# A change to a kernel

A Trainium2 kernel in Tile for eight cores. Each change is traced through the code before it is run; then its result is given, and at the end why.

## The inputs

From the reference program:

~~~python
kernel_name = 'mk_seq_preln_d1_jaxref_r4_5ad24f'
_drawn_inputs = setup_float32
def setup_float32(seed: int=0):
    np.random.seed(seed)
    _w = jnp.asarray
    def _L0_attn_setup():
        import jax, jax.numpy as jnp
        import numpy as np
        EMB = 256
        HEADS = 16
        key = jax.random.key(0)
        ks = jax.random.split(key, 6)
        s = 1.0 / np.sqrt(EMB)
        x = jax.random.normal(ks[0], (2, 512, EMB), dtype=jnp.float32)
        Wk = jax.random.normal(ks[1], (EMB, EMB), dtype=jnp.float32) * s
        Wq = jax.random.normal(ks[2], (EMB, EMB), dtype=jnp.float32) * s
        Wv = jax.random.normal(ks[3], (EMB, EMB), dtype=jnp.float32) * s
        Wo = jax.random.normal(ks[4], (EMB, EMB), dtype=jnp.float32) * s
        bo = jax.random.normal(ks[5], (EMB,), dtype=jnp.float32) * s
        return {'x': x, 'Wk': Wk, 'Wq': Wq, 'Wv': Wv, 'Wo': Wo, 'bo': bo}
    _L0_attn_in = _L0_attn_setup()
    def _L0_ffn_setup():
        import jax, jax.numpy as jnp
        import numpy as np
        B, T, D = (4, 512, 256)
        H, DH, E, SEL = (8, 64, 5, 2)
        def _topk_mask(logits, k):
            _, idx = jax.lax.top_k(logits, k)
            return jnp.sum(jax.nn.one_hot(idx, logits.shape[-1], dtype=logits.dtype), axis=-2)
        key = jax.random.key(0)
        ks = jax.random.split(key, 7)
        s = 0.02
        x = jax.random.normal(ks[0], (B, T, D), dtype=jnp.float32)
        Wq = jax.random.normal(ks[1], (D, H * DH), dtype=jnp.float32) * s
        Wk = jax.random.normal(ks[2], (D, H * DH), dtype=jnp.float32) * s
        Ws = jax.random.normal(ks[3], (D, H * E), dtype=jnp.float32) * s
        Wd = jax.random.normal(ks[4], (D, H * E), dtype=jnp.float32) * s
        Wv = jax.random.normal(ks[5], (E, D, DH), dtype=jnp.float32) * s
        Wo = jax.random.normal(ks[6], (E, DH, D), dtype=jnp.float32) * s
        return {'x': x, 'Wq': Wq, 'Wk': Wk, 'Ws': Ws, 'Wd': Wd, 'Wv': Wv, 'Wo': Wo}
    _L0_ffn_in = _L0_ffn_setup()
    _d = {'L0_attn_x': _L0_attn_in['x'], 'L0_attn_Wk': _L0_attn_in['Wk'], 'L0_attn_Wq': _L0_attn_in['Wq'], 'L0_attn_Wv': _L0_attn_in['Wv'], 'L0_attn_Wo': _L0_attn_in['Wo'], 'L0_attn_bo': _L0_attn_in['bo'], 'L0_ffn_Wq': _L0_ffn_in['Wq'], 'L0_ffn_Wk': _L0_ffn_in['Wk'], 'L0_ffn_Ws': _L0_ffn_in['Ws'], 'L0_ffn_Wd': _L0_ffn_in['Wd'], 'L0_ffn_Wv': _L0_ffn_in['Wv'], 'L0_ffn_Wo': _L0_ffn_in['Wo']}
    _x0 = _d['L0_attn_x']
    _d['L0_attn_x'] = jax.random.normal(jax.random.fold_in(jax.random.key(0), 1), (32, 512, 256), dtype=_x0.dtype)
    del _x0
    return _d
def setup_float32(seed=0):
    import zlib
    import numpy as np
    out = dict(_drawn_inputs(seed))
    spreads = {}
    factors = {'L0_attn_Wk': 2.908,
     'L0_attn_Wq': 2.859,
     'L0_ffn_Wq': 8.0,
     'L0_ffn_Wk': 8.0,
     'L0_ffn_Ws': 6.204,
     'L0_ffn_Wd': 5.668,
     'L0_ffn_Wv': 2.857,
     'L0_ffn_Wo': 2.765}
    for name, (base, spread) in spreads.items():
        noise = np.random.default_rng([zlib.crc32(name.encode()), seed]).standard_normal(out[name].shape)
        drawn = base * np.exp(spread * noise) if base else spread * noise
        out[name] = jnp.asarray(drawn.astype(out[name].dtype))
    for name, factor in factors.items():
        out[name] = (out[name] * factor).astype(out[name].dtype)
    return out
def setup_inputs():
    return {k: jnp.asarray(v).astype(jnp.bfloat16) for k, v in setup_float32(0).items()}
~~~

## The kernel

This version passes the check below.

~~~python
import concourse.tile as tile
import concourse.bass as bass
from concourse import mybir
from concourse.masks import make_identity
dt = mybir.dt
A = mybir.AluOpType
F = mybir.ActivationFunctionType
AX = mybir.AxisListType
BF = dt.bfloat16
FP = dt.float32
HF = dt.float16
NB = 4
LO, HI = 1e-30, 1e30
def input_shard_spec():
    return {}
def kernel(tc, ins, outs):
    nc = tc.nc
    x = ins["L0_attn_x"]
    out = outs[0]
    eps_ln = 1e-5
    from contextlib import ExitStack
    with ExitStack() as es:
        cst = es.enter_context(tc.sbuf_pool(name="cst", bufs=1))
        b2 = es.enter_context(tc.sbuf_pool(name="b2", bufs=2))
        b3 = es.enter_context(tc.sbuf_pool(name="b3", bufs=3))
        x4 = es.enter_context(tc.sbuf_pool(name="x4", bufs=3))
        pp = es.enter_context(tc.sbuf_pool(name="pp", bufs=6))
        psS = es.enter_context(tc.psum_pool(name="psS", bufs=3))
        psM = es.enter_context(tc.psum_pool(name="psM", bufs=2))
        pid = nc.sync.partition_id()
        xt = [cst.tile([128, 4, 256], BF, name=f"x{b}") for b in range(NB)]
        for b in range(1):
            nc.sync.dma_start(out=xt[b][:], in_=x[bass.ds(pid * NB + b, 1)].rearrange("o (p t) d -> p (o t) d", t=4))
        ident = cst.tile([128, 128], BF, name="ident")
        make_identity(nc, ident[:])
        identh = cst.tile([128, 128], HF, name="identh")
        wnat = {}
        natall = b3.tile([128, 2624], HF, name="PR")[:, 0:2048].bitcast(BF).rearrange("p (w c i) -> p w c i", w=4, c=2)
        for i, n in enumerate(["Wk", "Wq", "Wv", "Wo"]):
            wnat[n] = natall[:, i]
            eng = nc.scalar if i % 2 == 0 else nc.sync
            eng.dma_start(out=wnat[n], in_=ins["L0_attn_" + n][:].rearrange("(c p) i -> p c i", p=128))
        for b in range(1, NB):
            nc.sync.dma_start(out=xt[b][:], in_=x[bass.ds(pid * NB + b, 1)].rearrange("o (p t) d -> p (o t) d", t=4))
        bo = cst.tile([128, 256], BF, name="bo")
        nc.sync.dma_start(out=bo[:], in_=ins["L0_attn_bo"][:].unsqueeze(0).broadcast_to([128, 256]))
        wq2 = cst.tile([128, 2, 512], BF, name="wq2")
        nc.sync.dma_start(out=wq2[:], in_=ins["L0_ffn_Wq"][:].rearrange("(c p) n -> p c n", p=128))
        wk2 = cst.tile([128, 2, 512], BF, name="wk2")
        nc.sync.dma_start(out=wk2[:], in_=ins["L0_ffn_Wk"][:].rearrange("(c p) n -> p c n", p=128))
        wvg = cst.tile([128, 2, 400], BF, name="wvg")
        for c in range(2):
            nc.sync.dma_start(out=wvg[:, c, 0:320].rearrange("p (e k) -> p e k", e=5),
                              in_=ins["L0_ffn_Wv"][:, 128 * c:128 * c + 128, :].rearrange("e p k -> p e k"))
        nc.sync.dma_start(out=wvg[:, :, 320:360], in_=ins["L0_ffn_Ws"][:].rearrange("(c p) n -> p c n", p=128))
        nc.sync.dma_start(out=wvg[:, :, 360:400], in_=ins["L0_ffn_Wd"][:].rearrange("(c p) n -> p c n", p=128))
        wo2 = cst.tile([128, 3, 256], BF, name="wo2")
        nc.gpsimd.memset(wo2[:, 2, :], 0.0)
        wo2f = ins["L0_ffn_Wo"][:].rearrange("e k d -> (e k) d")
        nc.sync.dma_start(out=wo2[:, 0:2, :], in_=wo2f[0:256, :].rearrange("(c p) d -> p c d", p=128))
        nc.sync.dma_start(out=wo2[0:64, 2, :], in_=wo2f[256:320, :])
        mhalf = cst.tile([128, 4], FP, name="mhalf")
        nc.gpsimd.memset(mhalf[:], -0.5)
        V1 = [cst.tile([128, 4, 336], HF, name=f"V1_{i}") for i in range(2)]
        V2 = [cst.tile([128, 4, 8, 66], HF, name=f"V2_{i}") for i in range(3)]
        for i in range(2):
            nc.gpsimd.memset(V1[i][:, :, 0:288].rearrange("p t (h d) -> p t h d", d=18)[:, :, :, 16:18], 1.0)
            nc.gpsimd.memset(V1[i][:, :, 288:336], 1.0)
        for i in range(3):
            nc.gpsimd.memset(V2[i][:, :, :, 64:66], 1.0)
        G = cst.tile([128, 2 * NB], FP, name="G")
        ones1 = cst.tile([128, 1], BF, name="ones1")
        nc.gpsimd.memset(ones1[:], 1.0)
        SS = [cst.tile([128, 1344], HF, name=f"SS{i}") for i in range(2)]
        for i in range(2):
            nc.gpsimd.memset(SS[i][:, 1280:1344], 0.0)
        R1 = cst.tile([128, NB + 1, 64], FP, name="R1")
        R2 = cst.tile([128, NB + 1, 32], FP, name="R2")
        wT = {}
        pmask = cst.tile([128, 2], FP, name="pmask")
        st = [dict() for _ in range(NB)]
        from contextlib import nullcontext
        hp = nullcontext
        queue = {"D": [], "P": []}
        order = [0]
        def later(eng, chain, cost, fn, deadline=1000, ready=0):
            order[0] += 1
            queue[eng].append((deadline, order[0], chain, ready, cost, fn))
            queue[eng].sort(key=lambda q: q[:2])
        def pop(eng, now):
            seen = set()
            for q in queue[eng]:
                if q[2] not in seen and q[3] <= now:
                    queue[eng].remove(q)
                    q[5]()
                    return q[4]
                seen.add(q[2])
            return 0
        def pending(chain):
            return any(q[2] == chain for e in "DP" for q in queue[e])
        def flush(chain):
            while pending(chain):
                for e in "DP":
                    for q in [q for q in queue[e] if q[2] == chain]:
                        queue[e].remove(q)
                        q[5]()
        def ln_stats(src, n):
            bs = b3.tile([128, n, 6], FP, name=f"bs{n}")
            mv = b3.tile([128, n, 2], FP, name=f"mv{n}")
            for t in range(n):
                nc.vector.bn_stats(bs[:, t, :], src[t])
            for t in range(n):
                nc.vector.bn_aggr(mv[:, t, :], bs[:, t, :])
            ve = b3.tile([128, n], FP, name=f"ve{n}")
            nc.vector.tensor_scalar(ve[:], mv[:, :, 1], eps_ln, None, A.add)
            rs = b3.tile([128, n], FP, name=f"rs{n}")
            nc.gpsimd.tensor_tensor(rs[:], ve[:], mhalf[:, 0:n], A.pow)
            credit["P"] -= 0.25 * n
            return mv, rs
        def ln_apply(src, n, mv, rs, eng):
            xn = b2.tile([128, n, 256], HF, name=f"xn{n}")
            for t in range(n):
                eng.tensor_scalar(xn[:, t, :], src[t], mv[:, t, 0:1], rs[:, t:t + 1], A.subtract, A.mult)
            if eng is nc.gpsimd:
                credit["P"] -= 0.53 * n
            return xn
        credit = {"E": 0.0, "D": 0.0, "P": 0.0}
        def transpose_all(src, n, name):
            tp = psM.tile([128, 2, 128 * n], HF, name="m")
            for k in range(2):
                for t in range(n):
                    nc.tensor.transpose(tp[:, k, 128 * t:128 * t + 128], src[t][:, 128 * k:128 * k + 128], identh[:])
            d = b2.tile([128, 2, 128 * n], HF, name=name)
            with hp():
                nc.vector.tensor_copy(d[:], tp[:])
            return d
        def prep_first():
            def evac(eng, dst, src):
                if eng is nc.scalar:
                    nc.scalar.activation(dst, src, F.Copy)
                else:
                    eng.tensor_copy(dst, src)
            def wtrans(n, eng):
                tp = psM.tile([128, 2, 256], BF, name="m")
                for c in range(2):
                    for k in range(2):
                        nc.tensor.transpose(tp[:, k, 128 * c:128 * c + 128], wnat[n][:, c, 128 * k:128 * k + 128], ident[:])
                t = cst.tile([128, 2, 256], BF, name=f"wT{n}")
                evac(eng, t[:], tp[:])
                wT[n] = t
            src = [xt[0][:, t, :] for t in range(4)]
            bs = b3.tile([128, 4, 6], FP, name="bs4")
            mv = b3.tile([128, 4, 2], FP, name="mv4")
            for t in range(4):
                nc.vector.bn_stats(bs[:, t, :], src[t])
            for t in range(4):
                nc.vector.bn_aggr(mv[:, t, :], bs[:, t, :])
            ve = b3.tile([128, 4], FP, name="ve4")
            nc.vector.tensor_scalar(ve[:], mv[:, :, 1], eps_ln, None, A.add)
            rs = b3.tile([128, 4], FP, name="rs4")
            nc.gpsimd.tensor_tensor(rs[:], ve[:], mhalf[:], A.pow)
            wtrans("Wk", nc.scalar)
            wtrans("Wq", nc.scalar)
            nc.vector.tensor_copy(identh[:], ident[:])
            for par in range(2):
                nc.vector.tensor_reduce(pmask[:, par:par + 1], ident[:].rearrange("p (s two d) -> p s two d", two=2, d=16)[:, :, par, :], AX.XY, A.add)
            wtrans("Wv", nc.scalar)
            wtrans("Wo", nc.scalar)
            nm = b3.tile([128, 4], FP, name="nm4")
            nc.vector.scalar_tensor_tensor(nm[:], mv[:, :, 0], -1.0, rs[:], A.mult, A.mult)
            xn = b2.tile([128, 4, 256], HF, name="xn4")
            for t in range(4):
                nc.vector.tensor_scalar(xn[:, t, :], src[t], rs[:, t:t + 1], nm[:, t:t + 1], A.mult, A.add)
            tp = [psS.tile([128, 512], HF, name="S") for _ in range(2)]
            for t in range(4):
                for k in range(2):
                    nc.tensor.transpose(tp[k][:, 128 * t:128 * t + 128], xn[:, t, 128 * k:128 * k + 128], identh[:])
            xT = b2.tile([128, 2, 512], HF, name="xT1")
            evac(nc.vector, xT[:, 0, :], tp[0][:])
            evac(nc.scalar, xT[:, 1, :], tp[1][:])
            qT = b2.tile([128, 2, 512], HF, name="q1T")
            kT = b2.tile([128, 2, 2, 512], HF, name="k1T")
            for c in range(2):
                kd = b2.tile([128, 512], HF, name="kd")
                for w, dst, eng in (("Wk", kd[:], nc.vector), ("Wq", qT[:, c, :], nc.scalar)):
                    ps = psM.tile([128, 512], FP, name="m")
                    for k in range(2):
                        nc.tensor.matmul(ps[:], wT[w][:, k, 128 * c:128 * c + 128], xT[:, k, :], start=(k == 0), stop=(k == 1))
                    evac(eng, dst, ps[:])
                for par in range(2):
                    nc.vector.tensor_scalar(kT[:, c, par, :], kd[:], pmask[:, par:par + 1], None, A.mult)
            st[0].update(q1=qT, k1=kT)
            return xT
        def prep_first_v(xT):
            for tp in range(2):
                ps = psM.tile([128, 2, 256], FP, name="m")
                for j in range(2):
                    t = 2 * tp + j
                    for k in range(2):
                        nc.tensor.matmul(ps[:, j, :], xT[:, k, 128 * t:128 * t + 128], wT["Wv"][:, k, :], start=(k == 0), stop=(k == 1))
                with hp():
                    nc.vector.tensor_copy(V1[0][:, 2 * tp:2 * tp + 2, 0:288].rearrange("p t (h d) -> p t h d", d=18)[:, :, :, 0:16], ps[:].rearrange("p t (h d) -> p t h d", d=16))
                yield 0.55, 0.6, 0
        def check(R, slot):
            n = R.free_size()
            t = b2.tile([128, 64], FP, name="chk")
            nc.vector.tensor_scalar(t[:, 0:n], R, LO, None, A.is_ge)
            nc.vector.scalar_tensor_tensor(t[:, 0:n], R, HI, t[:, 0:n], A.is_le, A.mult)
            nc.vector.tensor_reduce(G[:, slot:slot + 1], t[:, 0:n], AX.X, A.min)
        def proj(w, xT, j, dst):
            ps = psM.tile([128, 512], FP, name="m")
            for k in range(2):
                nc.tensor.matmul(ps[:], w[:, k, 128 * j:128 * j + 128], xT[:, k, :], start=(k == 0), stop=(k == 1))
            with hp():
                nc.vector.tensor_copy(dst, ps[:])
        def prep1(b):
            src = [xt[b][:, t, :] for t in range(4)]
            mv, rs = ln_stats(src, 4)
            xn = ln_apply(src, 4, mv, rs, nc.gpsimd)
            yield 0, 1.8, 5
            xT = transpose_all([xn[:, t, :] for t in range(4)], 4, "xT1")
            yield 0.6, 0.65, 1
            qT = b2.tile([128, 2, 512], HF, name="q1T")
            kT = b2.tile([128, 2, 2, 512], HF, name="k1T")
            for c in range(2):
                kd = b2.tile([128, 512], HF, name="kd")
                proj(wT["Wk"], xT, c, kd[:])
                for par in range(2):
                    later("P", ("k", b), 1.05, lambda c=c, par=par, kd=kd: nc.gpsimd.tensor_scalar(kT[:, c, par, :], kd[:], pmask[:, par:par + 1], None, A.mult), need[("p", b)])
                yield 0.55, 0.6, 0
                proj(wT["Wq"], xT, c, qT[:, c, :])
                yield 0.55, 0.6, 0
                ps = psM.tile([128, 2, 256], FP, name="m")
                for j in range(2):
                    t = 2 * c + j
                    for k in range(2):
                        nc.tensor.matmul(ps[:, j, :], xT[:, k, 128 * t:128 * t + 128], wT["Wv"][:, k, :], start=(k == 0), stop=(k == 1))
                with hp():
                    nc.vector.tensor_copy(V1[b % 2][:, 2 * c:2 * c + 2, 0:288].rearrange("p t (h d) -> p t h d", d=18)[:, :, :, 0:16], ps[:].rearrange("p t (h d) -> p t h d", d=16))
                yield 0.55, 0.6, 0
            st[b].update(q1=qT, k1=kT)
        def resid(b):
            st[b]["x2"] = x4.tile([128, 4, 256], FP, name="x2")
            for hf in range(2):
                later("P", ("r", b), 1.1, lambda hf=hf: nc.gpsimd.tensor_tensor(st[b]["x2"][:, 2 * hf:2 * hf + 2, :], xt[b][:, 2 * hf:2 * hf + 2, :], bo[:].unsqueeze(1).broadcast_to([128, 2, 256]), A.add), 0)
        def mid(b, hf):
            O1 = st[b]["O1"]
            ts = (2 * hf, 2 * hf + 1)
            if hf == 0:
                resid(b)
                st[b]["mo"] = b3.tile([128, 4, 40, 2], HF, name="mo")
            x2, mo = st[b]["x2"], st[b]["mo"]
            credit["P"] -= pop("P", now[0]) if hf == 0 else 0
            oT = transpose_all([O1[:, t, :] for t in ts], 2, "oT")
            yield 0.3, 0.35, 1
            flush(("r", b))
            ps = psM.tile([128, 2, 256], FP, name="m")
            for j in range(2):
                for k in range(2):
                    nc.tensor.matmul(ps[:, j, :], oT[:, k, 128 * j:128 * j + 128], wT["Wo"][:, k, :], start=(k == 0), stop=(k == 1))
            with hp():
                nc.vector.tensor_tensor(x2[:, ts[0]:ts[1] + 1, :], ps[:], x2[:, ts[0]:ts[1] + 1, :], A.add)
            yield 0.8, 0.6, 0
            src = [x2[:, t, :] for t in ts]
            mv, rs = ln_stats(src, 2)
            yield 0, 1.0, 2
            xn = ln_apply(src, 2, mv, rs, nc.vector)
            yield 0, 0.6, 1
            xT = transpose_all([xn[:, j, :] for j in range(2)], 2, "xT2")
            yield 0.3, 0.35, 1
            xv = b2.tile([128, 2, 320], HF, name="xv")
            gl = b2.tile([128, 2, 16, 5], FP, name="gl")
            for j in range(2):
                ps = psM.tile([128, 400], FP, name="m")
                for k in range(2):
                    nc.tensor.matmul(ps[:], xT[:, k, 128 * j:128 * j + 128], wvg[:, k, :], start=(k == 0), stop=(k == 1))
                with hp():
                    nc.vector.tensor_copy(gl[:, j, :, :], ps[:, 320:400].rearrange("p (g e) -> p g e", e=5))
                    nc.vector.tensor_scalar(xv[:, j, :], ps[:, 0:320], 0.5, None, A.mult)
                yield 0.45, 0.55, 0
            yield 0, 0, 1
            glf = gl[:].rearrange("p t g e -> p (t g) e")
            th = b2.tile([128, 2, 40], FP, name="th")
            nc.scalar.activation(th[:], gl[:, :, 0:8, :], F.Tanh, scale=0.5)
            m1 = b2.tile([128, 32], FP, name="m1")
            eq = b2.tile([128, 32, 5], FP, name="eq")
            m1b = m1[:].unsqueeze(2).broadcast_to([128, 32, 5])
            msk = b2.tile([128, 2, 80], HF, name="msk")
            wv = b2.tile([128, 2, 40, 2], HF, name="wv")
            ch, dl = ("v", b, hf), need[("m", b, hf)]
            def top_a():
                nc.vector.tensor_reduce(m1[:], glf, AX.X, A.max)
                nc.vector.tensor_tensor(eq[:], glf, m1b, A.is_equal)
            def top_b():
                nc.vector.scalar_tensor_tensor(eq[:], eq[:], -1e30, glf, A.mult, A.add)
                nc.vector.tensor_reduce(m1[:], eq[:], AX.X, A.max)
            def top_c():
                nc.vector.tensor_tensor(msk[:].rearrange("p t (g e) -> p (t g) e", e=5), glf, m1b, A.is_ge)
                for j in range(2):
                    nc.vector.scalar_tensor_tensor(wv[:, j, :, :], th[:, j, :].unsqueeze(2).broadcast_to([128, 40, 2]), 1.0,
                                                   msk[:, j, 0:40].unsqueeze(2).broadcast_to([128, 40, 2]), A.add, A.mult)
            later("D", ch, 0.5, top_a, dl)
            later("D", ch, 0.5, top_b, dl)
            later("D", ch, 0.55, top_c, dl)
            if hf == 0:
                st[b]["qk2"] = b3.tile([128, 4, 2, 512], HF, name="qk2")
            qk2 = st[b]["qk2"]
            def vtile(j):
                t = {}
                def alloc():
                    t["pr"] = b3.tile([128, 2624], HF, name="PR")[:, 0:2560].rearrange("p (h e k) -> p h e k", h=8, e=5)
                def adds():
                    pr = t["pr"]
                    e, sp = ("D", 0.45) if (b, ts[j]) == (3, 3) else ("P", 1.1)
                    eng = nc.vector if e == "D" else nc.gpsimd
                    s1 = b2.tile([128, 8, 2, 64], HF, name="s1")
                    s2 = b2.tile([128, 8, 64], HF, name="s2")
                    for hh in range(2):
                        later(e, ch, sp, lambda hh=hh: eng.tensor_tensor(s1[:, 4 * hh:4 * hh + 4], pr[:, 4 * hh:4 * hh + 4, 0:2, :], pr[:, 4 * hh:4 * hh + 4, 2:4, :], A.add), dl)
                    later(e, ch, sp, lambda: eng.tensor_tensor(s2[:], s1[:, :, 0, :], s1[:, :, 1, :], A.add), dl)
                    later(e, ch, sp, lambda: eng.tensor_tensor(V2[b % 3][:, ts[j], :, 0:64], s2[:], pr[:, :, 4, :], A.add), dl)
                moe_prod(lambda: t["pr"], lambda: xv[:, j, :].rearrange("p (e k) -> p e k", e=5).unsqueeze(1).broadcast_to([128, 8, 5, 64]), lambda: wv[:, j, :, :],
                         ch, dl, alloc, adds)
            vtile(0)
            vtile(1)
            later("D", ch, 0.16, lambda: nc.vector.tensor_copy(mo[:, ts[0]:ts[1] + 1], msk[:, :, 40:80].unsqueeze(3).broadcast_to([128, 2, 40, 2])), dl)
            for p in range(4):
                ps = psM.tile([128, 2, 256], FP, name="m")
                for i, w in enumerate((wq2, wk2)):
                    for k in range(2):
                        nc.tensor.matmul(ps[:, i, :], w[:, k, 128 * p:128 * p + 128], xT[:, k, :], start=(k == 0), stop=(k == 1))
                nc.vector.tensor_copy(qk2[:, p, :, 256 * hf:256 * hf + 256], ps[:])
                yield 0.55, 0.6, 0
        def moe_prod(pr, a, w, chain, deadline, before, after):
            def piece(h0, h1):
                if h0 == 0:
                    before()
                nc.vector.tensor_tensor(pr()[:, h0:h1].rearrange("p h e (a b) -> p h e a b", b=2),
                                        a()[:, h0:h1].rearrange("p h e (a b) -> p h e a b", b=2),
                                        w()[:, 5 * h0:5 * h1].rearrange("p (h e) b -> p h e b", e=5).unsqueeze(3).broadcast_to([128, h1 - h0, 5, 32, 2]), A.mult)
                if h1 == 8:
                    after()
            for h0, h1, c in ((0, 3, 0.57), (3, 6, 0.57), (6, 8, 0.4)):
                later("D", chain, c, lambda h0=h0, h1=h1: piece(h0, h1), deadline)
        def fin(b, cc, half, mode):
            O2, mo, x2, y = st[b]["O2"], st[b]["mo"], st[b]["x2"], st[b]["y"]
            src, t_ = {}, {}
            ch = ("f", b, half)
            dl = now[0] + 16
            flush(("v", b, half))
            def prod(t):
                def alloc():
                    pr = src[t] = t_[t] = b3.tile([128, 2624], HF, name="PR")
                    if mode == "pe":
                        nc.vector.memset(pr[:, 2560:2624], 0.0)
                def after():
                    if mode != "pe":
                        pr = src[t]
                        ss = SS[t % 2]
                        src[t] = ss
                        for hh in range(2):
                            later(*(("P", ch, 1.3) if mode == "pool" else ("D", ch, 0.4)), lambda hh=hh: (nc.gpsimd if mode == "pool" else nc.vector).tensor_tensor(ss[:, 640 * hh:640 * hh + 640], pr[:, 640 * hh:640 * hh + 640], pr[:, 1280 + 640 * hh:1280 + 640 * hh + 640], A.add), dl)
                moe_prod(lambda: t_[t][:, 0:2560].rearrange("p (h e k) -> p h e k", h=8, e=5), lambda: O2[:, t, :, :].unsqueeze(2).broadcast_to([128, 8, 5, 64]),
                         lambda: mo[:, t, :, :], ch, dl, alloc, after)
            nh = 8 if mode == "pe" else 4
            t0, t1 = 2 * half, 2 * half + 1
            prod(t0)
            prod(t1)
            yield "wait", ch, 2 if mode == "pool" else 0
            uts = {}
            for t in (t0, t1):
                tp = psM.tile([128, 3, 128], FP, name="m")
                for k in range(3):
                    for h in range(nh):
                        nc.tensor.matmul(tp[:, k, :], src[t][:, 320 * h + 128 * k:320 * h + 128 * k + 128], identh[:], start=(h == 0), stop=(h == nh - 1))
                uT = uts[t] = b2.tile([128, 3, 128], HF, name="uT")
                if b >= 3:
                    nc.scalar.activation(uT[:], tp[:], F.Copy)
                else:
                    nc.vector.tensor_copy(uT[:], tp[:])
                yield 0.07 * 3 * nh, 0.5, 1
            if b != SAFE:
                yield "next"
            ps = psM.tile([128, 2, 256], FP, name="m")
            for t in (t0, t1):
                for k in range(3):
                    nc.tensor.matmul(ps[:, t - t0, :], uts[t][:, k, :], wo2[:, k, :], start=(k == 0), stop=(k == 2))
            if (b, half) == (3, 1):
                nc.vector.tensor_reduce(yl[:, 512:513], G[:], AX.X, A.min)
                nc.vector.tensor_copy(yl[:, 513:514], yl[:, 512:513])
                ydst, pay = yl[:, 0:512].rearrange("p (t d) -> p t d", t=2), yl[:]
            else:
                ydst = y[:, t0:t1 + 1, :]
                pay = ydst.rearrange("p t d -> p (t d)")
            nc.vector.tensor_tensor(ydst, ps[:], x2[:, t0:t1 + 1, :], A.add)
            yield 0.8, 0.6, 0
            if b == SAFE:
                return
            ov = out[:].rearrange("(r b) (p t) d -> b p r t d", b=NB, t=4)[b]
            if b >= 2:
                i = 2 * (b - 2) + half
                dst, sem = every3[i], cc.sems[2 + i]
                cc.remote_dma_broadcast_einops(dst[:], pay, remote_sem=sem, repeat="R p f -> S p R f")
                yield 0, 0, 3
                cc.wait_inc(sem, 16, acquire=[dst[:]])
                nc.sync.dma_start(out=ov[:, :, t0:t1 + 1, :], in_=dst[:, :, 0:512].rearrange("p r (t d) -> p r t d", t=2))
            elif half == 1:
                cc.remote_dma_broadcast_einops(every[b][:], y[:].rearrange("p t d -> p (t d)"), remote_sem=cc.sems[b], repeat="R p f -> S R p f")
                yield 0, 0, 4
                cc.wait_inc(cc.sems[b], 16, acquire=[every[b][:]])
                nc.sync.dma_start(out=out[:].rearrange("(r b) (p t) d -> b r p (t d)", b=NB, t=4)[b], in_=every[b][:])
        class A1:
            def __init__(self, b, c, par, qt):
                self.b, self.c, self.par, self.qt = b, c, par, qt
            def S(self):
                b, c, par, qt = self.b, self.c, self.par, self.qt
                if "O1" not in st[b]:
                    st[b]["O1"] = b2.tile([128, 4, 256], HF, name="O1")
                qT, kT = st[b]["q1"], st[b]["k1"]
                S = [psS.tile([128, 2, 4, 128], FP, name="S") for _ in range(2)]
                for kt in range(4):
                    for s in range(4):
                        nc.tensor.matmul(S[s // 2][:, s % 2, kt, :], kT[32 * s:32 * s + 32, c, par, 128 * kt:128 * kt + 128],
                                         qT[32 * s:32 * s + 32, c, 128 * qt:128 * qt + 128], start=True, stop=True)
                self.P = []
                for i in range(2):
                    p = pp.tile([128, 2, 4, 128], BF, name="P")
                    nc.scalar.activation(p[:], S[i][:], F.Exp, scale=1.0 / 16.0)
                    self.P.append(p)
            def PV(self):
                b, c, par, qt = self.b, self.c, self.par, self.qt
                acc = psM.tile([128, 4, 64], FP, name="m")
                for s in range(4):
                    h = 8 * c + 2 * s + par
                    for kt in range(4):
                        nc.tensor.matmul(acc[:, s, :], self.P[s // 2][:, s % 2, kt, :], V1[b % 2][:, kt, 18 * h:18 * h + 64],
                                         start=(kt == 0), stop=(kt == 3))
                o = ((c * 2 + par) * 4 + qt) * 4
                r = R1[:, b, o:o + 4]
                dst = st[b]["O1"][:, qt, 128 * c:128 * c + 128].rearrange("p (s two d) -> p s two d", two=2, d=16)[:, :, par, :]
                nc.vector.reciprocal(r, acc[:, :, 16])
                nc.vector.tensor_tensor(dst, acc[:, :, 0:16], r.unsqueeze(2).broadcast_to([128, 4, 16]), A.mult)
        class A2:
            def __init__(self, b, qh, p):
                self.b, self.qh, self.p = b, qh, p
            def S(self):
                b, qh, p = self.b, self.qh, self.p
                if "O2" not in st[b]:
                    st[b]["O2"] = b3.tile([128, 4, 8, 64], HF, name="O2")
                    st[b]["y"] = b2.tile([128, 4, 256], BF, name="y")
                qk2 = st[b]["qk2"]
                self.P = []
                for kh in range(2):
                    S = psS.tile([128, 2, 2, 256], FP, name="S")
                    for k in range(2):
                        for h in range(2):
                            kt = 2 * kh + k
                            nc.tensor.matmul(S[:, h, k, :], qk2[64 * h:64 * h + 64, p, 1, 128 * kt:128 * kt + 128],
                                             qk2[64 * h:64 * h + 64, p, 0, 256 * qh:256 * qh + 256], start=True, stop=True)
                    pt = pp.tile([128, 2, 2, 256], BF, name="P")
                    nc.scalar.activation(pt[:], S[:], F.Exp, scale=0.125)
                    self.P.append(pt)
            def PV(self):
                b, qh, p, P = self.b, self.qh, self.p, self.P
                o = (qh * 4 + p) * 4
                acc = psM.tile([128, 2, 2, 65], FP, name="m")
                for h in range(2):
                    for j in range(2):
                        for kt in range(4):
                            nc.tensor.matmul(acc[:, j, h, :], P[kt // 2][:, h, kt % 2, 128 * j:128 * j + 128], V2[b % 3][:, kt, 2 * p + h, 0:65],
                                             start=(kt == 0), stop=(kt == 3))
                r = R2[:, b, o:o + 4].rearrange("p (t s) -> p t s", t=2)
                with hp():
                    nc.vector.reciprocal(r, acc[:, :, :, 64])
                    nc.vector.tensor_tensor(st[b]["O2"][:, 2 * qh:2 * qh + 2, 2 * p:2 * p + 2, :], acc[:, :, :, 0:64],
                                            r.unsqueeze(3).broadcast_to([128, 2, 2, 64]), A.mult)
        a1 = lambda b: [("a1", b, A1(b, c, par, qt)) for qh in range(2) for c in range(2) for par in range(2) for qt in (2 * qh, 2 * qh + 1)]
        a2 = lambda b: [("a2", b, A2(b, qh, p)) for qh in range(2) for p in range(4)]
        phases = a1(0) + a1(1) + a2(0) + a1(2) + a2(1)[:4] + a1(3) + a2(1)[4:] + a2(2) + a2(3)
        LAG = 2
        now = [0]
        SAFE = 4
        need = {}
        for i, (kind, b, ph) in enumerate(phases):
            for key in ([("p", b)] if kind == "a1" else [("m", b, 0), ("m", b, 1)]):
                need.setdefault(key, i if kind == "a1" else i - 3)
        for key in (("p", SAFE), ("m", SAFE, 0), ("m", SAFE, 1)):
            need[key] = 1000
        every = [nc.dram_tensor(f"ev{b}", [8, 128, 1024], BF) for b in range(2)]
        every3 = [cst.tile([128, 8, 512 + 2 * (i == 3)], BF, name=f"ev3_{i}") for i in range(4)]
        yl = cst.tile([128, 514], BF, name="yl")
        with tc.collective(replica_groups=[list(range(8))], shared_outs=[e[:] for e in every + every3], sems=6) as cc:
            threads = []
            done = set()
            def start(key, gen, delay):
                threads.append([key, gen, now[0] + delay, need.get(key, now[0] + 20), None, 0])
                threads.sort(key=lambda t: t[3])
            def step(th):
                try:
                    r = next(th[1])
                    if r == "next":
                        fins.pop(0)
                        if fins:
                            start(*fins[0])
                        return 0, 0
                    if r[0] == "wait":
                        th[4], th[5] = r[1], r[2]
                        return 0, 0
                    pe, dve, delay = r
                    th[2] = now[0] + delay
                    return pe, dve
                except StopIteration:
                    threads.remove(th)
                    done.add(th[0])
                    if th[0] == ("p", 0):
                        start(("p", 1), prep1(1), 3)
                    return 0, 0
            def ready(th):
                if th[4] is not None:
                    if pending(th[4]):
                        return False
                    th[4], th[2] = None, now[0] + th[5]
                return th[2] <= now[0]
            fins = []
            a2done = set()
            def aux():
                while credit["E"] > 0 and credit["D"] > 0:
                    for th in threads:
                        if ready(th):
                            pe, dve = step(th)
                            credit["E"] -= pe
                            credit["D"] -= dve
                            if dve:
                                credit["D"] -= pop("D", now[0])
                            break
                    else:
                        break
                for e in "DP":
                    while credit[e] > 0:
                        c = pop(e, now[0])
                        if not c:
                            break
                        credit[e] -= c
            def finish(key):
                while fins and fins[0][0] == key:
                    th = [t for t in threads if t[0] == key][0]
                    if th[4] is not None:
                        flush(th[4])
                        th[4] = None
                    step(th)
            def drain(key):
                while key not in done:
                    th = [t for t in threads if t[0] == key][0]
                    if th[4] is not None:
                        flush(th[4])
                        th[4] = None
                    step(th)
            with tc.manual_schedule(engines={mybir.EngineType.PE, mybir.EngineType.Activation, mybir.EngineType.DVE, mybir.EngineType.Pool}):
                xT0 = prep_first()
                start(("p", 0), prep_first_v(xT0), 0)
                n = len(phases)
                i = -1
                while i < n + LAG or threads:
                    i += 1
                    now[0] = i
                    credit["E"] = min(credit["E"], 0.3) + 0.9
                    credit["D"] = min(credit["D"], 0.6) + 2.2
                    credit["P"] = min(credit["P"], 0.6) + 1.9
                    if i < n:
                        kind, b, ph = phases[i]
                        for key in ([("p", b)][:b] if kind == "a1" else [("m", b, 0), ("m", b, 1)]):
                            drain(key)
                        if kind == "a1":
                            flush(("k", b))
                        ph.S()
                    j = i - LAG
                    if i == 1:
                        drain(("p", 0))
                    if 0 <= j < n:
                        kind, b, ph = phases[j]
                        if kind == "a2":
                            for hf in range(2):
                                flush(("v", b, hf))
                        credit["D"] -= pop("D", now[0])
                        ph.PV()
                        credit["D"] -= 0.25 if kind == "a1" else 0.45
                        credit["D"] -= pop("D", now[0])
                        if kind == "a1" and ph.qt % 2 == 1 and ph.c == 1 and ph.par == 1:
                            while fins and fins[0][0][1] <= b - 3:
                                finish(fins[0][0])
                            start(("m", b, ph.qt // 2), mid(b, ph.qt // 2), 1)
                            if ph.qt == 3 and b < 2:
                                start(("p", b + 2), prep1(b + 2), 1)
                        if kind == "a1" and ph.qt == 3 and ph.c == 1 and ph.par == 1:
                            later("D", ("g", b, 0), 0.4, lambda b=b: check(R1[:, b, :], 2 * b))
                        if kind == "a2" and ph.p == 3 and ph.qh == 1:
                            if b < 3:
                                later("D", ("g", b, 1), 0.4, lambda b=b: check(R2[:, b, :], 2 * b + 1))
                            else:
                                for g in [("g", k, m) for k in range(4) for m in range(2)]:
                                    flush(g)
                                check(R2[:, b, :], 2 * b + 1)
                        if kind == "a2" and ph.p == 3:
                            fins.append((("f", b, ph.qh), fin(b, cc, ph.qh, "pool" if b < 2 else "pe"), 1))
                            if len(fins) == 1:
                                start(*fins[0])
                    aux()
        def safe_rows(lhsT, rhs, scale, put):
            S = psS.tile([128, 512], FP, name="S")
            nc.tensor.matmul(S[:], lhsT, rhs, start=True, stop=True)
            mx = b2.tile([128, 1], FP, name="mx")
            nc.vector.tensor_reduce(mx[:], S[:], AX.X, A.max)
            nc.vector.tensor_scalar(mx[:], mx[:], -scale, None, A.mult)
            e = b2.tile([128, 512], HF, name="kd")
            nc.scalar.activation(e[:], S[:], F.Exp, bias=mx[:], scale=scale)
            tp = psM.tile([128, 4, 128], HF, name="m")
            for kt in range(4):
                nc.tensor.transpose(tp[:, kt, :], e[:, 128 * kt:128 * kt + 128], identh[:])
            put(tp)
        def safe_a1(ph):
            qT, kT = st[SAFE]["q1"], st[SAFE]["k1"]
            ph.P = [pp.tile([128, 2, 4, 128], BF, name="P")[:].bitcast(HF) for _ in range(2)]
            for s in range(4):
                safe_rows(qT[32 * s:32 * s + 32, ph.c, 128 * ph.qt:128 * ph.qt + 128], kT[32 * s:32 * s + 32, ph.c, ph.par, :], 1.0 / 16.0,
                          lambda tp: nc.vector.tensor_copy(ph.P[s // 2][:, s % 2], tp[:]))
        def safe_a2(ph):
            qk2 = st[SAFE]["qk2"]
            ph.P = [pp.tile([128, 2, 2, 256], BF, name="P")[:].bitcast(HF) for _ in range(2)]
            def put(tp, h, j):
                for kh in range(2):
                    nc.vector.tensor_copy(ph.P[kh][:, h, :, 128 * j:128 * j + 128], tp[:, 2 * kh:2 * kh + 2, :])
            for h in range(2):
                for j in range(2):
                    q0 = 256 * ph.qh + 128 * j
                    safe_rows(qk2[64 * h:64 * h + 64, ph.p, 0, q0:q0 + 128], qk2[64 * h:64 * h + 64, ph.p, 1, :], 0.125,
                              lambda tp: put(tp, h, j))
        def run(gen):
            for r in gen:
                for chain in (("k", SAFE), ("r", SAFE), ("v", SAFE, 0), ("v", SAFE, 1), ("f", SAFE, 0), ("f", SAFE, 1)):
                    flush(chain)
        gm = cst.tile([128, 1], FP, name="gm")
        bad = cst.tile([128, 1], BF, name="bad")
        badi = cst.tile([1, 1], dt.int32, name="badi")
        nc.vector.tensor_reduce(gm[:], every3[3][:, :, 512], AX.X, A.min)
        nc.vector.tensor_scalar(bad[:], gm[:], -1.0, 1.0, A.mult, A.add)
        pb = psM.tile([1, 1], FP, name="m")
        nc.tensor.matmul(pb[:], bad[:], ones1[:], start=True, stop=True)
        nc.vector.tensor_copy(badi[:], pb[:])
        flag = nc.values_load(badi[0:1, 0:1], min_val=0, max_val=128)
        with tc.If(flag > 0):
            with tc.For_i(0, 8 * NB, 1) as i:
                xs = b2.tile([128, 4, 256], BF, name="y")
                nc.sync.dma_start(out=xs[:], in_=x[bass.ds(i, 1)].rearrange("o (p t) d -> p (o t) d", t=4))
                xt.append(xs)
                st.append({"O1": b2.tile([128, 4, 256], HF, name="O1")})
                run(prep1(SAFE))
                for _, _, ph in a1(SAFE):
                    safe_a1(ph)
                    ph.PV()
                for hf in range(2):
                    run(mid(SAFE, hf))
                ys = b2.tile([128, 4, 256], BF, name="y")
                st[SAFE].update(O2=b3.tile([128, 4, 8, 64], HF, name="O2"), y=ys)
                for _, _, ph in a2(SAFE):
                    safe_a2(ph)
                    ph.PV()
                for half in range(2):
                    run(fin(SAFE, None, half, "pe"))
                nc.sync.dma_start(out=out[bass.ds(i, 1)].rearrange("o (p t) d -> p (o t) d", t=4), in_=ys[:])
~~~

## The check

Each version is built for the chip and then run in the instruction-level simulator with its race detector on. The run must end, and the outputs must be finite and agree with the reference within bounds. A version can fail by a data race, a semaphore race, a deadlock, NaN or inf, wrong values, a read of memory that it has not written, or a refusal by the build. The simulator fills memory that was never written with NaN and refuses most reads of bytes that still belong to an earlier tile. Tile gives a tile its slot at its first write; tiles of one tag take their slots in the order in which the code first writes them, while other ready work may be reordered; a deadlock over slots is found when the kernel is built.

## Change 1, to the kernel above

~~~diff
--- before.py
+++ after.py
@@ -311,7 +311,7 @@
                     t["pr"] = b3.tile([128, 2624], HF, name="PR")[:, 0:2560].rearrange("p (h e k) -> p h e k", h=8, e=5)
                 def adds():
                     pr = t["pr"]
-                    e, sp = ("D", 0.45) if (b, ts[j]) == (3, 3) else ("P", 1.1)
+                    e, sp = ("D", 0.45) if (b, hf) == (3, 1) else ("P", 1.1)
                     eng = nc.vector if e == "D" else nc.gpsimd
                     s1 = b2.tile([128, 8, 2, 64], HF, name="s1")
                     s2 = b2.tile([128, 8, 64], HF, name="s2")
@@ -476,7 +476,7 @@
                                             r.unsqueeze(3).broadcast_to([128, 2, 2, 64]), A.mult)
         a1 = lambda b: [("a1", b, A1(b, c, par, qt)) for qh in range(2) for c in range(2) for par in range(2) for qt in (2 * qh, 2 * qh + 1)]
         a2 = lambda b: [("a2", b, A2(b, qh, p)) for qh in range(2) for p in range(4)]
-        phases = a1(0) + a1(1) + a2(0) + a1(2) + a2(1)[:4] + a1(3) + a2(1)[4:] + a2(2) + a2(3)
+        phases = a1(0) + a1(1) + a2(0) + a1(2) + a2(1) + a1(3) + a2(2) + a2(3)
         LAG = 2
         now = [0]
         SAFE = 4
@@ -563,7 +563,7 @@
                 while i < n + LAG or threads:
                     i += 1
                     now[0] = i
-                    credit["E"] = min(credit["E"], 0.3) + 0.9
+                    credit["E"] = min(credit["E"], 0.3) + 0.95
                     credit["D"] = min(credit["D"], 0.6) + 2.2
                     credit["P"] = min(credit["P"], 0.6) + 1.9
                     if i < n:
~~~

### Trace

1. Hunks in order.
 - `(b, ts[j]) == (3, 3)` becomes `(b, hf) == (3, 1)`: the four adds of tile 2 of batch 3 move from Pool to DVE. Tags `PR` (3 slots), `s1`, `s2` (2 each) and `V2[0]` are touched.
 - `phases`: all of `a2(1)` precedes `a1(3)`. `a1(3)` moves from 60..75 to 64..79 and `a2(1)[4:]` from 76..79 to 60..63.
 - E credit goes from 0.9 to 0.95: issue order only.

2. Operands. The adds read `pr`, `s1`, `s2` and write `V2`, all HF in SBUF at partition 0. `eng` is local to each `adds()` call, so each lambda keeps its engine. `s1` and `s2` are written before they are read inside one chain. The fallback has b = 4, so the condition is false there. Closed.

3. Phase prerequisites. `need` is rebuilt from `phases`: ("p",3)=64, ("m",1)=53, ("m",2)=77, ("m",3)=85.
 - `mid(3,0)` starts at j=71, i=73; `mid(3,1)` at j=79, i=81. `a2(3)` begins at 88, after both threads have started.
 - `mid(1,·)` starts at i=25 and 33, ahead of 56.
 - `prep1(3)` starts at i=33, and `drain` plus `flush(("k", 3))` precede phase 64.

4. Rotating buffers. `V1[1]` is rewritten for batch 3 by `prep1(3)`. Can that come before batch 1's PVs are coded? `start(("p", b + 2), ...)` stands behind the last `a1(1)` PV, so no. `V2[0]` for batch 3 is written after i=80; `a2(0)` PVs end at i=41. `x2` has three slots; `finish` runs for `b - 3` before `mid(3,0)`. The remainder of `fin(0,1)` became available around i=42 and is far behind by 73. `y` has two slots, and fins run in list order. R1/R2 slices and G slots go by b, not by phase position.

5. Collective order. `fin(1,1)` is now appended at i=65 instead of 81, still after `fin(1,0)` and before `fin(2,0)` at 85. Each b or half keeps its own `cc.sems` index and destination, so no wait can be met by another increment.

6. Middle section, phases 56..79. Can `PR` slots lock when four products are coded before the Pool reads of the first? `mid(2,1)` starts at 57 and `fin(1,0)` at 61, against 33 and 37 one period earlier, and deadlines 77 against 53: everything shifts by 24. Pool now has no `prep1` work here (about 7 units less), so its adds are coded no later relative to DVE. No new overlap appears.

7. The end is the sharp place. With both adds on DVE, order numbers put them behind both tiles' products and the `mo` copy. Two `PR` slots therefore wait on later DVE instructions. `fin(2,0)` in "pe" mode holds two more until PE reads them. At i=90 `flush(("v", 3, 1))` codes those products before the PV on PE. Is a `PR` slot then waiting for a PE read coded after that PV?

8. Credits by hand. i=80..83: D spends on the v(3,0) work and is negative in `aux` at 82; `mid(3,1)` does its first step at 83. 84: Wo and `ln_stats`. 86: `ln_apply`; then `fin(2,0)` queues its products, and D pops about four pieces (0.57, 0.57, 0.4, 0.57). 87: two main pops end t1's product; D is about 0.4; the transpose of `mid(3,1)` leaves about 0.07; the fin may code t0's PE read here. 88: `drain` ends `mid(3,1)`, queueing v(3,1); after two pops D is about 0.3 and E positive, so the fin's next PE read is coded at 88. 89: `vt0` begins.

9. At the flush of i=90 the fin's t0 has therefore been read by coded PE matmuls. `vt0`, `vt1` and at most fin t1 need three slots, and three exist. Even with the 87 step missed, 88 supplies the t0 read. `fin(2,1)` products carry later deadlines and follow the v chain. The lock closes, by a narrow margin in the estimate.

10. `s1` slots: could DVE's two sets and Pool's v(3,0) sets lock? Each engine consumes its own `s1` before writing its next, so at most two are live. Pool's v(3,0) adds (8.8 units at 1.9) are coded by about 87.

11. Forecast: no certain fault. The riskiest access is the `PR` write of `vt1` on DVE at the flush; it is closed by the matmul on `src[t]` in `fin(2,0)` coded at 87 or 88. The remaining doubt is a slot deadlock from the hand-computed credits. A pass is expected.

Verdict before the run: it passes the check (chance of passing: 80 in 100).

### Result

The version deadlocked.

~~~text
concourse.bass_interp.DeadlockException: Deadlock detected!
Tile PR_5005 (needed by I-5006, InstTensorTensor from kernel.py::338) is waiting for a slot of tag 'PR' (without tag= or offset=, a tile's tag is its name) of pool 'b3' (bufs=3); all of that tag's slots are held by PR_4874, PR_4879, PR_4966.
If the tiles on a line above must be live at the same time, raise bufs= for their tag or give some of them another tag.
Core 0, ins I-5021, InstTensorTensor from kernel.py::338 deadlocked waiting for instruction I-5006, InstTensorTensor from kernel.py::338 to start in instruction I-5021
Core 0, ins I-5022, InstTensorTensor from kernel.py::338 deadlocked waiting for instruction I-5021, InstTensorTensor from kernel.py::338 to start in instruction I-5022
Core 0, ins I-5025, InstTensorCopy from kernel.py::326 deadlocked waiting for instruction I-5022, InstTensorTensor from kernel.py::338 to start in instruction I-5025
Core 0, ins I-5026, InstTensorTensor from kernel.py::319 deadlocked waiting for instruction I-5025, InstTensorCopy from kernel.py::326 to start in instruction I-5026
Core 0, ins I-5027, InstTensorTensor from kernel.py::319 deadlocked waiting for instruction I-5026, InstTensorTensor from kernel.py::319 to start in instruction I-5027
Core 0, ins I-5028, InstTensorTensor from kernel.py::320 deadlocked waiting for instruction I-5026, InstTensorTensor from kernel.py::319 to complete in instruction I-5028
Core 0, ins I-5028, InstTensorTensor from kernel.py::320 deadlocked waiting for instruction I-5027, InstTensorTensor from kernel.py::319 to complete in instruction I-5028
Core 0, ins I-5029, InstTensorTensor from kernel.py::321 deadlocked waiting for instruction I-5028, InstTensorTensor from kernel.py::320 to complete in instruction I-5029
Core 0, ins I-5030, InstTensorTensor from kernel.py::319 deadlocked waiting for instruction I-5006, InstTensorTensor from kernel.py::338 to complete in instruction I-5030
Core 0, ins I-5030, InstTensorTensor from kernels/til
~~~

## Trying a fix

The message says that `PR_5005`, first written by I-5006, finds its three `PR` slots held by `PR_4874`, `PR_4879` and `PR_4966`. The adds at line 319, I-5026 and I-5027, are queued on DVE behind I-5006, so `PR_5005` is likely the second v(3,1) tile and `PR_4966` the first. The other two are likely those of `fin(2,0)`: its products' deadline is `now[0] + 16`, v(3,1)'s is 85, so its last pieces stay queued and `"wait"` withholds both PE reads. Steps 8 and 9 assumed one coded. The `(b, hf) == (3, 1)` line set this off: Pool could free the first tile independently, but DVE adds queue behind the second tile's products. A repair can code the first tile's adds before them; the queue key does so on DVE. The message is cut in I-5030.

~~~diff
--- before.py
+++ after.py
@@ -314,10 +314,11 @@
                     e, sp = ("D", 0.45) if (b, hf) == (3, 1) else ("P", 1.1)
                     eng = nc.vector if e == "D" else nc.gpsimd
+                    da = dl - 1 if e == "D" else dl
                     s1 = b2.tile([128, 8, 2, 64], HF, name="s1")
                     s2 = b2.tile([128, 8, 64], HF, name="s2")
                     for hh in range(2):
-                        later(e, ch, sp, lambda hh=hh: eng.tensor_tensor(s1[:, 4 * hh:4 * hh + 4], pr[:, 4 * hh:4 * hh + 4, 0:2, :], pr[:, 4 * hh:4 * hh + 4, 2:4, :], A.add), dl)
-                    later(e, ch, sp, lambda: eng.tensor_tensor(s2[:], s1[:, :, 0, :], s1[:, :, 1, :], A.add), dl)
-                    later(e, ch, sp, lambda: eng.tensor_tensor(V2[b % 3][:, ts[j], :, 0:64], s2[:], pr[:, :, 4, :], A.add), dl)
+                        later(e, ch, sp, lambda hh=hh: eng.tensor_tensor(s1[:, 4 * hh:4 * hh + 4], pr[:, 4 * hh:4 * hh + 4, 0:2, :], pr[:, 4 * hh:4 * hh + 4, 2:4, :], A.add), da)
+                    later(e, ch, sp, lambda: eng.tensor_tensor(s2[:], s1[:, :, 0, :], s1[:, :, 1, :], A.add), da)
+                    later(e, ch, sp, lambda: eng.tensor_tensor(V2[b % 3][:, ts[j], :, 0:64], s2[:], pr[:, :, 4, :], A.add), da)
                 moe_prod(lambda: t["pr"], lambda: xv[:, j, :].rearrange("p (e k) -> p e k", e=5).unsqueeze(1).broadcast_to([128, 8, 5, 64]), lambda: wv[:, j, :, :],
                          ch, dl, alloc, adds)
~~~

With `da` one below `dl`, the first tile's four adds sort ahead of the second tile's products, so DVE frees its own slot and needs no PE read. `flush` takes a snapshot, and adds queued during it would still come last; the gap between I-5006 and I-5021 suggests the first tile's products are coded before that flush. No tile or byte is added. A later slot lock, hidden until now, is the remaining risk. Chance of passing: 85 in 100.

The patched version passed the check.

The run confirms that coding the first tile's adds before the second tile's products removes the lock; it was not run on a chip. The patch cures the fault and keeps all three hunks. It gives up coding the second tile's products ahead of those adds. `flush` is another place to mend: adds queued during its snapshot still come last. The readings of the tile names were marked likely; the ids bear them out. PR_4874 and PR_4879 are five apart, which is the tile, memset and three product pieces of a `fin` tile in "pe" mode. No run tested a hunk alone.

## Why change 1 failed

The rule: an engine that `tc.manual_schedule` keeps in code order, and that fills the slots of a tag and also empties them, must have the emptying instruction coded before a write that needs the slot, unless another holder is sure to be released. `later` gives the adds their order numbers only when the last product piece is coded, so at an equal deadline they sort behind tile 3's products. Before the change tile 2's adds were on Pool, which could release its slot without DVE.

On a chip. The build stops while the instructions are being ordered, so no program exists and nothing reaches a chip.

The trace in hindsight. Step 7 asked the right question; steps 8 and 9 closed it wrongly. Step 8 says "the fin's next PE read is coded at 88" with "E positive", and step 9 rests on "88 supplies the t0 read".

The ids contradict this. From PR_4879 to PR_4966 is 87: 35 for the `S()` and `PV()` of i=88 (16, since that `S()` also makes `O2` and `y`, and 19), 49 for the rest of `mid(3,1)` after its transpose, with the three top pieces, and three for the fin's t1: its tile, the memset and one piece. No room remains for t1's other two pieces or for the fin's matmuls. Step 8's "D pops about four pieces" at 86 and "two main pops end t1's product" at 87 are therefore false as well: the `PV()` of 87 has no room after PR_4874, so both fin tiles were begun after it.

Step 8's "89: `vt0` begins" is also off: a full `S()` and `PV()` follow PR_4966, so it began at 88. Seven pieces of v(3,1) were coded before i=90 and only four in the phase pops, so `aux` popped three with D positive. They went ahead of t1's last two pieces by their deadline, so the fin was still held by its "wait", whatever E was. Step 11's "coded at 87 or 88" is false for the same reason.

Without any credit sum, step 7's order already showed that safety hung on one credit-scheduled read, a margin step 9 called narrow and then accepted. The patched version takes that read out of the question, provided that the first tile's last product piece is coded before the `flush` of i=90, as the ids show it was in the failed build: the first tile's slot then comes back from DVE itself.

To carry over. When a buffer's consumers move onto an engine that `tc.manual_schedule` keeps in code order and that also writes the next buffers of that tag, check that each is coded before the next first write. If not, count the other holders' releases, including every credit and every earlier deadline that delays them.
